# A change to a kernel

A Trainium2 kernel in raw Bass. Each change is traced through the code before it is run; then its result is given, and at the end why.

## The inputs

From the reference program:

~~~python
kernel_name = 'mk_lm_tower_d1_tok_ids4096_r4_ade688'
~~~

The reference program's inputs, by name, type and shape:

~~~text
x: int32 [16, 512]
L0_tok_W: float32 [1024, 4100]
L0_tok_b: float32 [1024]
L0_attn_Win: float32 [128, 1024]
L0_attn_bin: float32 [128]
L0_attn_ln1_w: float32 [4, 128]
L0_attn_ln1_b: float32 [4, 128]
L0_attn_phz_re: float32 [4, 128]
L0_attn_phz_im: float32 [4, 128]
L0_attn_lc_re: float32 [4, 128]
L0_attn_lc_im: float32 [4, 128]
L0_attn_sc_lin: float32 [4, 128]
L0_attn_ln2_w: float32 [4, 128]
L0_attn_ln2_b: float32 [4, 128]
L0_attn_W1: float32 [4, 512, 128]
L0_attn_b1: float32 [4, 512]
L0_attn_W2: float32 [4, 128, 512]
L0_attn_b2: float32 [4, 128]
L0_attn_lnl_w: float32 [128]
L0_attn_lnl_b: float32 [128]
L0_attn_Wout: float32 [1024, 128]
L0_attn_bout: float32 [1024]
L0_ffn_W: float32 [1024, 1024]
L0_ffn_bias: float32 [1024]
L0_ffn_A: float32 [16, 16, 1024]
L0_ffn_Bf: float32 [16, 1024, 16]
L0_ffn_coeffs: float32 [16]
L0_ffn_scales: float32 [16]
~~~

## The kernel

This version passes the check below. Parts that the changes do not touch are left out, as marked.

~~~python
import concourse.bass as bass
from concourse import mybir
from contextlib import ExitStack
P = 128
ABSMAX = bass.bass_isa.ReduceOp.absmax
VOCAB, DIM, DFF, DEPTH = 1024, 128, 512, 4
NSEQ, SEQ = 16, 512
ORDER = 4
EXP = 16 * 16
TILES = NSEQ * SEQ // P
TPS = SEQ // P
# ... lines 12 to 17 stand in the diff
ZUP = 256.0
# ... lines 19 to 27 left out
E, T = 0, 1
GATHERS = [
# ... lines 30 to 34 left out
    [[(4, 1)], [(5, 0), (3, 3), (4, 2)]],
# ... lines 36 to 62 stand in the diff
    [[], [(0, 0), (1, 0), (2, 0), (3, 0)]],
# ... lines 64 to 68 left out
]
# ... lines 70 to 85 stand in the diff
    HV = VOCAB // 2
    VC = VOCAB // P
    FC = DFF // P
    KC = EXP // P
    ctx = ExitStack()
    with ctx:
        def sb(name, shape, dt=f32):
            return ctx.enter_context(nc.sbuf_tensor(name, shape, dt))
        def pb(name, shape, dt=f32):
            return ctx.enter_context(nc.psum_tensor(name, shape, dt))
        def sem(name):
            return ctx.enter_context(nc.semaphore(name))
# ... lines 98 to 103 stand in the diff
        w1l = sb("w1l", [P, DEPTH * DFF], f16)
        w2 = sb("w2", [P, DEPTH, FC, DIM])
# ... lines 106 to 108 left out
        cosT = sb("cosT", [P, DEPTH, SEQ])
        sinT = sb("sinT", [P, DEPTH, SEQ])
# ... lines 111 to 113 left out
        G = sb("G", [P, RING, WIDE])
        h = [sb("hA", [P, TPS, DIM]), sb("hB", [P, TPS, DIM])]
        conv = sb("conv", [P, 6, SEQ])
# ... lines 117 to 121 left out
        fg = sb("fg", [P, FC, SEQ])
        fy = sb("fy", [P, SEQ])
        lzn = sb("lzn", [P, SEQ])
# ... lines 125 to 127 left out
        tokb_row = sb("tokb_row", [P, WIDE])
# ... lines 129 to 139 left out
        TC = pb("TC", [P, SEQ])
        TF = pb("TF", [P, SEQ])
        F1 = [pb("F1a", [P, SEQ]), pb("F1b", [P, SEQ])]
        FO = pb("FO", [P, VOCAB])
        FW = pb("FW", [P, VOCAB])
# ... lines 145 to 150 stand in the diff
        win_sb = conv[:, 4:6, :].rearrange("p a b -> p (a b)")
        winT = ezT[0][:, :, :].rearrange("p a b -> p (a b)").bitcast(f32).rearrange("p (v d) -> p v d", v=VC)
# ... lines 153 to 159 stand in the diff
        wof = bias_row
        weff = we[:, :, :, :].rearrange("p v h o -> p (v h o)").bitcast(f32).rearrange("p (v o) -> p v o", v=VC)
        wsum = [FO, FW]
        def S(n, w=DEPTH):
            return sm[:, n:n + w]
        mag2, mag, rad, inv, cs1, sn1, t1, t2, t3, u0r, u0i = (S(4 * n) for n in range(11))
        cm, sm_ = S(44), S(48)
        wmax, wsc, wds = S(52, 3), S(56, 3), S(60, 3)
        bp4, lw = S(64, 1), S(66, 2)
        wmaxp = S(70, 3)
        stw, mvw = S(74, 12), S(86, 2)
# ... lines 171 to 176 stand in the diff
            sem(n) for n in ("par_in", "idx_in", "rows_in", "win_in", "w1_in", "wo_in", "w2_in",
# ... lines 178 to 189 stand in the diff
            "win_centred", "win_transposed", "win_t_copied", "bp_product", "bp_done"))
        s_ptp, s_pte, s_ptt, s_ptr = (sem(n) for n in (
            "ptab_product", "ptab_evacuated", "ptab_turned", "ptab_rows"))
# ... lines 193 to 199 stand in the diff
        s_g = [sem("gathered_sum%d" % n) for n in range(STEPS)]
        s_gp = [sem("gathered_projected%d" % n) for n in range(STEPS)]
        s_dT, s_dc, s_dp = sem("direct_turned"), sem("direct_copied"), sem("direct_product")
        s_one = sem("constant_rows")
# ... lines 204 to 206 left out
        f_st, f_mv, f_ve, f_rs, f_z, f_zT, f_zh, f_zl, f_f1, f_g, f_f2, f_y, f_yT, f_h = (sem("ffn_" + n) for n in (
            "stats", "meanvar", "vareps", "rstd", "z", "zT", "zh", "zl", "f1", "g", "f2", "y", "yT", "h"))
# ... lines 209 to 213 left out
        s_out = [sem("out_dma0"), sem("out_dma1")]
        s_out_b = sem("out_dma_second_half")
        def after(eng, s, v):
            if not (isinstance(v, int) and v <= 0):
                eng.wait_ge(s, v)
        def held(eng, v):
            return v if isinstance(v, int) else eng.to_reg(v)
        class Round:
# ... lines 222 to 233 left out
            def tiles(self, plan):
# ... lines 235 to 241 stand in the diff
                if self.n == 0:
                    return self.tiles(EARLY_PROJECTED[k][part])
                return self.tiles(LATE_PROJECTED[part]) if self.n == 1 and k == 0 else []
# ... lines 245 to 251 stand in the diff
            def ffn_first(self, k):
# ... lines 253 to 263 left out
        def _(sp):
# ... lines 265 to 272 left out
            sp.dma_start(par[:, :], cols).then_inc(s_par, 16)
            sp.dma_start(win_sb, win).then_inc(s_win, 16)
            sp.dma_start(bin_row[:, :], bin_.partition_broadcast(P)).then_inc(s_rows, 16)
            sp.dma_start(w1f, w1t).then_inc(s_w1, 16)
# ... lines 277 to 283 stand in the diff
            sp.dma_start(w2[:, :, :, :], w2t).then_inc(s_w2, 16)
            for b in range(2, 8):
                block_in(b)
            sp.wait_ge(s_lo, 2)
            sp.dma_start(bias_row, ffn_bias.partition_broadcast(P)).then_inc(s_bf, 16)
            sp.wait_ge(s_dp, STEPS * 2)
            sp.wait_ge(s_ptt, 9)
            sp.dma_start(la, lora_a).then_inc(s_lora, 16)
# ... lines 292 to 299 stand in the diff
            for v in range(0, VC, 2):
                sp.dma_start(weff[:, v:v + 2, :], ffn_wt[:, v:v + 2, :]).then_inc(s_weff, 16)
# ... lines 302 to 312 left out
            sp.wait_ge(s_out[0], 16 * TILES // 2)
            sp.wait_ge(s_out[1], 16 * TILES // 2)
            sp.wait_ge(s_out_b, 16 * TILES)
# ... lines 316 to 342 stand in the diff
                pool.wait_ge(s_ptd[1], 16 * min((last + 1) // 2, 4))
                if last == 8:
# ... lines 345 to 374 stand in the diff
# ... lines 375 to 380 left out
            def body(r):
                p = r.p
                for k in range(STEPS):
                    def gathers(part):
                        for t, q in r.early_tokens(k, part):
# ... lines 386 to 396 stand in the diff
# ... lines 397 to 401 left out
                    if r.ffn(k) and not r.ffn_first(k) and not (r.first and k == 1):
                        rstd("f", TPS, f_mv, f_ve, f_rs, STEPS * p + k - 1)
# ... lines 404 to 413 stand in the diff
                        pool.wait_ge(c_x, u + 1)
                        after(pool, c_y, u)
                        nc.gpsimd.tensor_tensor(cxc, cx, cosT[:, L, :], ALU.mult).then_inc(c_rot, 1)
                        nc.gpsimd.tensor_tensor(cxs, cx, sinT[:, L, :], ALU.mult).then_inc(c_rot, 1)
# ... lines 418 to 428 stand in the diff
                    for t in r.stats_at(k):
                        if not (k == 0 and t % STEPS == STEPS - 1):
                            rstd("i", 1, i_mv, i_ve, i_rs, t, t % STEPS)
# ... lines 432 to 446 stand in the diff
                    act.wait_ge(s_dT, n + 1)
                    after(act, s_dp, n - 1)
                    nc.scalar.activation(GT[n % 2], F1[n % 2][:, :], ACT.Copy).then_inc(s_dc, 1)
            def high(dst, src, n):
                nc.scalar.activation(dst, src, ACT.Identity, scale=wsc[:, n:n + 1]).then_inc(s_hi, 1)
            def rows_copied(b):
# ... lines 453 to 470 stand in the diff
                act.wait_ge(s_ptp, 2 * b + 2)
                if b >= 2:
                    act.wait_ge(s_ptt, b - 1)
                nc.scalar.activation(ptT[b % 2][:, 0:n], FO[:, HV * (b % 2):HV * (b % 2) + n], ACT.Identity, bias=bp4).then_inc(s_pte, 1)
                if b >= 1:
                    rows_copied(b - 1)
                if b == 8:
                    rows_copied(8)
            def weights_high():
                act.wait_ge(s_scaled, 1)
# ... lines 481 to 490 stand in the diff
                act.wait_ge(s_scaled, 3)
                nc.scalar.activation(we[:, LORA_ORDER[i], 0, :], wsum[i % 2][:, :], ACT.Identity, scale=wsc[:, 0:1]).then_inc(s_whi, 1)
            def body(r):
                p = r.p
                for k in range(STEPS):
                    u, uf, tau, L, Lf = STEPS * p + k, STEPS * p + k - 1, STEPS * (p - 1) + k, k // 2, (k - 1) % STEPS // 2
                    def x_conv():
                        act.wait_ge(c_zT, u + 1)
                        after(act, c_yT, u)
                        nc.scalar.activation(cx, TC[:, :], ACT.Silu, bias=pcol("ln1_b", L), scale=pcol("ln1_w", L)).then_inc(c_x, 1)
# ... lines 501 to 508 stand in the diff
                        after(act, f_f1, 4 * uf)
                        nc.scalar.activation(fzh[:, :], TF[:, :], ACT.Copy, scale=ZUP).then_inc(f_zh, 1)
# ... lines 511 to 554 left out
# ... lines 555 to 566 stand in the diff
# ... lines 567 to 570 left out
        def _(pe):
# ... lines 572 to 608 left out
            def table_half(i):
                b, half = i // 2, i % 2
                if b >= 2:
                    pe.wait_ge(s_pte, b - 1)
                if b < 8:
                    n, src = 512, wblk[b % 2][half]
                    pe.wait_ge(s_wblk[b % 2][half], 16 * (b // 2 + 1))
                else:
                    n, src = ROWS - 8 * 512, wtail[:, 4 * half:4 * half + 4, :]
                    pe.wait_ge(s_wt, 16)
                for v in range(4):
                    last = mm(FO[:, HV * (b % 2):HV * (b % 2) + n], winT[:, 4 * half + v, :], src[:, v, :],
                              start=half == 0 and v == 0, stop=half == 1 and v == 3)
                last.then_inc(s_ptp, 1)
                if half == 1 and b >= 1:
                    turn_block(b - 1)
                if i == 17:
                    turn_block(8)
            def direct(s):
# ... lines 628 to 631 left out
                for t in range(TPS):
# ... lines 633 to 638 left out
                    for half in range(2):
                        n = 2 * tile + half
                        pe.wait_ge(s_dc, n + 1)
                        for v in range(4):
# ... lines 643 to 648 stand in the diff
                mm(dst, wh, ah, start=start, stop=False)
                mm(dst, wl, ah, start=False, stop=False)
                return mm(dst, wh, al, start=False, stop=stop)
            def lora(i):
                v, dst = LORA_ORDER[i], wsum[i % 2]
# ... lines 654 to 667 left out
            def body(r):
                p = r.p
                for k in range(STEPS + 1 if r.n == ROUNDS else STEPS):
# ... lines 671 to 735 left out
                    if r.first and k == 1:
# ... lines 737 to 742 stand in the diff
# ... lines 743 to 746 left out
# ... lines 747 to 762 stand in the diff
# ... lines 763 to 765 left out
                    def set_up(part):
                        for i in r.at(HALVES, k, part):
                            table_half(i)
# ... lines 769 to 774 stand in the diff
# ... lines 775 to 804 left out
                    if r.ffn(k) and r.end(k) and k == 0:
# ... lines 806 to 808 left out
                        if dense:
# ... lines 810 to 819 stand in the diff
            V = nc.vector
            done = [0]
            def chain(ins):
                done[0] += 1
# ... lines 824 to 829 stand in the diff
            chain(V.tensor_tensor(t1, pcol("phz_re", 0, 4), pcol("phz_re", 0, 4), ALU.mult))
            chain(V.tensor_tensor(t2, pcol("phz_im", 0, 4), pcol("phz_im", 0, 4), ALU.mult))
            V.tensor_tensor(mag2, t1, t2, ALU.add).then_inc(s_dv, 1)
# ... lines 833 to 836 left out
            V.tensor_scalar(win_sb, win_sb, mvw[:, 0:1], None, ALU.subtract).then_inc(s_winc, 1)
            dve.wait_ge(s_const, 2)
            chain(V.tensor_scalar(nsel, ident[:, 0:1].to_broadcast([P, P]), -1.0, None, ALU.mult))
# ... lines 840 to 847 stand in the diff
                for L in range(DEPTH):
                    chain(V.tensor_scalar(w1f[:, DFF * L:DFF * L + DFF], w1f[:, DFF * L:DFF * L + DFF], pcol("ln2_w", L), None, ALU.mult))
                V.tensor_reduce(wmaxp[:, 1:2], w1f, AX.X, ALU.max, apply_absolute_value=True).then_inc(s_max, 1)
# ... lines 851 to 853 left out
                V.tensor_reduce(wmaxp[:, 2:3], wof, AX.X, ALU.max, apply_absolute_value=True).then_inc(s_max, 1)
            def weights_low():
                dve.wait_ge(s_hi, 1)
# ... lines 857 to 865 stand in the diff
                chain(V.tensor_scalar(wsc[:, n:n + 1], wsc[:, n:n + 1], WUP, None, ALU.mult))
                V.nop().then_inc(s_scaled, 1)
# ... lines 868 to 886 left out
            chain(V.tensor_tensor(t3, t1, t2, ALU.add))
# ... lines 888 to 914 stand in the diff
# ... lines 915 to 942 left out
            def body(r):
                p = r.p
                for k in range(r.steps()):
# ... lines 946 to 979 left out
                    def ffn_sum():
                        dve.wait_ge(f_yT, uf + 1)
                        V.tensor_tensor(fy[:, :] if Lf == DEPTH - 1 else flat(hf), flat(hf), TF[:, :], ALU.add).then_inc(f_h, 1)
                    if r.ffn_first(k):
                        z_ffn()
# ... lines 985 to 990 stand in the diff
                    if layers and k < 2:
# ... lines 992 to 994 left out
                        else:
                            for t in range(TPS * v, TPS * v + TPS):
# ... lines 997 to 1002 stand in the diff
                            slot = TPS * k + t
# ... lines 1004 to 1093 left out
                    def largest_dense():
                        dve.wait_ge(s_weff, 16 * VC // 2)
                        for q in range(VC // 2):
# ... lines 1097 to 1103 stand in the diff
                        chain(V.tensor_tensor(wmax[:, 0:1], t1[:, 0:1], bmax, ALU.max))
# ... lines 1105 to 1134 left out
                            tile_stats(t)
# ... lines 1136 to 1143 stand in the diff
                            lora_sum(i)
# ... lines 1145 to 1152 left out
                        if r.ffn_first(k):
# ... lines 1154 to 1162 stand in the diff
                            end_low()
# ... lines 1164 to 1172 left out
                        if r.first and k == 4:
# ... lines 1174 to 1179 stand in the diff
                            lora_low(i)
# ... lines 1181 to 1183 left out
def kernel(x, L0_tok_W, L0_tok_b, L0_attn_Win, L0_attn_bin, L0_attn_ln1_w, L0_attn_ln1_b, L0_attn_phz_re,
# ... lines 1185 to 1216 left out
    nc = bacc.Bacc("TRN2", target_bir_lowering=False, num_devices=1)
# ... lines 1218 to 1224 stand in the diff
~~~

## The check

Each version is built for the chip and then run in the instruction-level simulator with its race detector on. The run must end, and the outputs must be finite and agree with the reference within bounds. A version can fail by a data race, a semaphore race, a deadlock, NaN or inf, wrong values, a read of memory that it has not written, or a refusal by the build. The simulator fills memory that was never written with NaN and refuses most reads of bytes that still belong to an earlier tile.

## Change 1, to the kernel above

~~~diff
--- before.py
+++ after.py
@@ -12,6 +12,7 @@
 STEPS = 2 * TPS
 ROUNDS = NSEQ // 2
 ROWS = ORDER * (VOCAB + 1)
+HALF = ROWS // 2
 WIDE = VOCAB + DIM
 RING = 2 * STEPS
 EPS = 1e-5
@@ -36,27 +37,16 @@
     [[(5, 1)], [(6, 0), (4, 3), (5, 2), (6, 1)]],
     [[(5, 3)], [(7, 0), (6, 2), (7, 1), (6, 3)]],
 ]
-GATHERS_SECOND = [
-    [[], []],
-    [[], []],
-    [[(0, 0)], [(1, 0), (2, 0), (0, 1)]],
-    [[(1, 1)], [(3, 0), (0, 2), (2, 1), (1, 2)]],
-    [[(0, 3)], [(4, 0), (1, 3), (2, 2), (3, 1)]],
-    [[(2, 3)], [(5, 0), (4, 1), (3, 2), (5, 1)]],
-    [[(3, 3)], [(6, 0), (4, 2), (5, 2), (6, 1)]],
-    [[(4, 3)], [(7, 0), (5, 3), (6, 2), (7, 1), (6, 3)]],
-]
 EARLY_TOKENS = [
-    [[], [(0, 0), (1, 0), (2, 0), (3, 0)]],
-    [[(0, 2)], [(1, 2), (2, 2), (3, 2)]],
-    [[(0, 3)], [(1, 3), (2, 3), (3, 3)]],
+    [[], [(0, 0), (1, 0)]],
+    [[(2, 0)], [(3, 0), (0, 1), (1, 1), (2, 1), (3, 1), (0, 2), (1, 2)]],
+    [[(2, 2)], [(3, 2), (0, 3), (1, 3), (2, 3), (3, 3)]],
     [[(4, 0)], [(5, 0), (6, 0), (7, 0)]],
     [[(4, 1)], [(5, 1), (6, 1), (7, 1)]],
     [[(4, 2)], [(5, 2), (6, 2), (7, 2)]],
     [[(4, 3)], [(5, 3), (6, 3), (7, 3)]],
     [[], []],
 ]
-EARLY_AHEAD = [(0, 1), (1, 1), (2, 1), (3, 1)]
 EARLY_PROJECTED = [
     [[], []],
     [[], []],
@@ -70,16 +60,16 @@
 LATE_PROJECTED = [[(-4, 3)], [(-3, 3), (-2, 3), (-1, 3)]]
 STATS = [[-2, -1], [], [], [0], [1], [2], [3], [4, 5]]
 STATS_FIRST = [[], [], [], [0, 1], [2, 3], [], [], [4, 5]]
-STATS_SECOND = [[-2, -1], [], [], [], [], [0, 1], [2], [3, 4]]
-STATS_THIRD = [[-3, -2, -1]]
-HALVES = {2: ([10], [11], [12, 13]), 3: ([14], [15], [16, 17])}
-BLOCKS = {2: [5, 6], 3: [7, 8]}
+HALVES = {0: ([0, 1], [], [2, 3]), 1: ([4, 5], [], [6, 7]), 2: ([8], [9], [10, 11]), 3: ([12], [13], [14, 15, 16, 17])}
+BLOCKS = {2: [4, 5], 3: [6, 7, 8]}
+COPIES = {(0, 5): 3, (0, 6): 3, (0, 7): 2, (1, 1): 2, (1, 2): 2, (1, 3): 2, (1, 4): 2}
+COPY_ORDER = [(q, n) for q in (2, 3, 0, 1) for n in range(4)]
 LORA = {5: ([], [0], [1]), 6: ([], [2], [3]), 7: ([4, 5], [6], [7])}
 LORA_EARLY = {6: [0, 1], 7: [4, 5]}
 LORA_LATE = {6: [2, 3], 7: [6, 7]}
 LORA_ORDER = [1, 2, 3, 4, 5, 6, 7, 0]
 def program(nc, idx, tok_wt, tok_w, cols, tok_b, win, bin_, w1t, w2t, woutt, bout, ffn_wt, ffn_bias,
-            lora_a, lora_bt, out, ptab, comb):
+            lora_a, lora_bt, out, ptab, comb_lo, comb_hi):
     f32, f16, bf16, i32 = mybir.dt.float32, mybir.dt.float16, mybir.dt.bfloat16, mybir.dt.int32
     u32 = mybir.dt.uint32
     ALU, ACT, AX = mybir.AluOpType, mybir.ActivationFunctionType, mybir.AxisListType
@@ -98,6 +88,7 @@
         ident = sb("ident", [P, P])
         par = sb("par", [P, PWIDTH])
         idx_sb = sb("idx_sb", [P, TILES, ORDER], i32)
+        idx_hi = sb("idx_hi", [P, TILES, ORDER // 2], i32)
         eps_t = sb("eps_t", [P, TPS])
         mhalf = sb("mhalf", [P, TPS])
         w1h = sb("w1h", [P, DEPTH * DFF], f16)
@@ -145,6 +136,7 @@
         wblk = [[we[:, 4 * b + 2 * n:4 * b + 2 * n + 2, :, :].rearrange("p a b c -> p (a b c)").bitcast(f32).rearrange("p (v j) -> p v j", v=4)
                  for n in range(2)] for b in range(2)]
         wtail = sb("wtail", [P, VC, ORDER])
+        dg = sb("dg", [P, 4])
         GT = [AR[:, HV * n:HV * n + HV] for n in range(2)]
         ptT = [AR[:, VOCAB + HV * n:VOCAB + HV * n + HV] for n in range(2)]
         pt_rows = [AR[:, 2 * VOCAB + HV * n:2 * VOCAB + HV * n + HV].rearrange("p (t d) -> p t d", t=4) for n in range(2)]
@@ -153,7 +145,8 @@
         w1f = w2[:, :, :, :].rearrange("p a b c -> p (a b c)")
         la = AR[:, 0:2 * VOCAB].rearrange("p (k i) -> p k i", k=KC)
         lb = [AR[:, 2 * VOCAB:3 * VOCAB], ezT[1][:, :, :].rearrange("p a b -> p (a b)").bitcast(f32)]
-        tmp = [conv[:, 2 * n:2 * n + 2, :].rearrange("p a b -> p (a b)").rearrange("p (l m) -> p l m", l=DEPTH) for n in range(2)]
+        tmp = [fg[:, 2 * n:2 * n + 2, :].rearrange("p a b -> p (a b)") for n in range(2)]
+        tmp_late = [lb[1][:, HV * n:HV * n + HV] for n in range(2)]
         nsel, mix = oh[:, 0:P], oh[:, P:2 * P]
         bout_row = ezT[1][:, :, :].rearrange("p a b -> p (a b)").bitcast(f32)
         bias_row = lz[:, :, :].rearrange("p a b -> p (a b)").bitcast(f32)
@@ -171,6 +164,7 @@
         t4 = S(88)
         dmax, dmaxp, wpart = S(92, 3), S(96, 3), S(100, 4)
         bmax = S(104, 1)
+        cm2, sm2 = S(108), S(112)
         def pcol(name, n=0, w=1):
             return par[:, PCOLS[name][0] + n:PCOLS[name][0] + n + w]
         s_par, s_idx, s_rows, s_win, s_w1, s_wo, s_w2, s_weff, s_lora, s_bo = (
@@ -178,12 +172,15 @@
                              "ffnw_in", "lora_in", "bout_in"))
         s_wblk = [[sem("wblk_in%d%d" % (b, n)) for n in range(2)] for b in range(2)]
         s_tb, s_bf, s_wt = sem("tok_b_in"), sem("ffn_bias_in"), sem("wblk_tail_in")
-        s_cw, s_cp = sem("comb_rows_copied"), [sem("comb_products_out0"), sem("comb_products_out1")]
+        s_cw = [sem("comb_rows_copied%d" % q) for q in range(ORDER)]
+        s_mT, s_md, s_mo, s_mx = (sem(n) for n in ("max_turned", "max_diagonal", "max_spread", "max_known"))
+        s_cp = [sem("comb_products_out0"), sem("comb_products_out1")]
         s_const = sem("consts")
         s_idx2 = sem("idx_offset")
         s_dv = sem("dve_setup")
         s_lo_chain = sem("vector_setup_chain")
         s_pl = sem("pool_setup")
+        s_turns = sem("late_cos_sin")
         s_rad = sem("radius")
         s_pmag = sem("magnitude")
         s_winc, s_winp, s_winT, s_bpp, s_bp = (sem(n) for n in (
@@ -193,7 +190,7 @@
         s_ptd = [sem("ptab_out0"), sem("ptab_out1")]
         s_ptl = sem("ptab_out_last")
         s_b1m, s_bom, s_lom = sem("b1_product"), sem("bo_product"), sem("lora_product")
-        s_lbs, s_lad, s_max, s_red = sem("lora_b_weighted"), sem("lora_added"), sem("wmax_part"), sem("wmax_all")
+        s_lbs, s_lad, s_max = sem("lora_b_weighted"), sem("lora_added"), sem("wmax_part")
         s_hi, s_lo, s_whi, s_wlo = sem("w_hi"), sem("w_lo"), sem("dense_hi"), sem("dense_lo")
         s_fill = sem("g_filled")
         s_scaled = sem("w_scale")
@@ -235,7 +232,7 @@
                 got = [(STEPS * (self.n + 1) + j, q) for j, q in plan]
                 return [(t, q) for t, q in got if t < TILES]
             def gathers(self, k, part):
-                return [] if self.n == 0 else self.tiles((GATHERS_SECOND if self.n == 1 else GATHERS)[k][part])
+                return [] if self.n == 0 else self.tiles(GATHERS[k][part])
             def early_tokens(self, k, part):
                 return self.tiles(EARLY_TOKENS[k][part]) if self.n == 0 else []
             def early_projected(self, k, part):
@@ -245,7 +242,7 @@
             def stats_at(self, k):
                 if k >= STEPS:
                     return []
-                plan = (STATS_FIRST if self.n == 0 else STATS_SECOND if self.n == 1 else STATS_THIRD if self.n == 2 and k == 0 else STATS)[k]
+                plan = (STATS_FIRST if self.n == 0 else STATS)[k]
                 return [t for t in (STEPS * (self.n + 1) + j for j in plan) if t < TILES]
             def last(self, k):
                 return k < 2 and self.n >= 1
@@ -277,7 +274,7 @@
             sp.dma_start(wof, woutt).then_inc(s_wo, 16)
             sp.dma_start(bout_row, bout.partition_broadcast(P)).then_inc(s_bo, 16)
             sp.dma_start(wtail[:, :, :], tokv[:, :, 8 * 512:ROWS]).then_inc(s_wt, 16)
-            sp.wait_ge(s_g[TPS - 1], 16 * (ORDER - 1))
+            sp.wait_ge(s_g[STEPS - 1], 16)
             block_in(0)
             block_in(1)
             sp.wait_ge(s_lo, 1)
@@ -292,8 +289,9 @@
             for b in range(2):
                 sp.wait_ge(s_ptd[b], 64)
             sp.wait_ge(s_ptl, 16)
-            sp.wait_ge(s_cp[0], 16 * 5)
+            sp.wait_ge(s_cp[0], 16 * 7)
             sp.wait_ge(s_cp[1], 16 * 4)
+            sp.wait_ge(s_turns, 2)
             for q in range(KC):
                 sp.dma_start(lb[q], lora_bt[:, q, :]).then_inc(s_lora, 16)
             sp.wait_ge(s_ptp, 16)
@@ -316,27 +314,29 @@
             for b in range(2):
                 sp.wait_ge(s_ptd[b], 64)
             sp.wait_ge(s_ptl, 16)
-            sp.wait_ge(s_cp[0], 16 * 5)
+            sp.wait_ge(s_cp[0], 16 * 7)
             sp.wait_ge(s_cp[1], 16 * 4)
-            sp.wait_ge(s_cw, 16 * ORDER)
+            for q in range(ORDER):
+                sp.wait_ge(s_cw[q], 64)
         @block.gpsimd
         def _(pool):
             nc.gpsimd.memset(ident[:, :], 0.0).then_inc(s_pl, 1)
             nc.gpsimd.memset(eps_t[:, :], EPS)
             nc.gpsimd.memset(lzn[:, :], 1.0)
             nc.gpsimd.memset(tokb_row[:, VOCAB:WIDE], 0.0).then_inc(s_one, 1)
+            nc.gpsimd.memset(wmaxp, 0.0)
             nc.gpsimd.memset(mhalf[:, :], -0.5).then_inc(s_const, 1)
             pool.wait_ge(s_pl, 1)
             nc.gpsimd.affine_select(out=ident[:, :], in_=ident[:, :], compare_op=ALU.not_equal, fill=1.0, base=0,
                                     pattern=[[-1, P]], channel_multiplier=1).then_inc(s_const, 1)
-            def gather(dst, table, t, q, done):
-                nc.gpsimd.indirect_dma_start(dst, None, table, bass.IndirectOffsetOnAxis(ap=idx_sb[:, t, q:q + 1].bitcast(u32), axis=0),
+            def gather(dst, table, rows, done):
+                nc.gpsimd.indirect_dma_start(dst, None, table, bass.IndirectOffsetOnAxis(ap=rows.bitcast(u32), axis=0),
                                              compute_op=ALU.add).then_inc(done, 16)
             def tokens(t, q):
                 if q == 0:
                     pool.wait_ge(s_fill, t + 1)
                 after(pool, s_g[t % STEPS], 64 * (t // STEPS) + 16 * q)
-                gather(G[:, t % RING, 0:VOCAB], tok_wt, t, q, s_g[t % STEPS])
+                gather(G[:, t % RING, 0:VOCAB], tok_wt, idx_sb[:, t, q:q + 1], s_g[t % STEPS])
             def projected(t, q):
                 last = ((q + 1) * (VOCAB + 1) - 1) // 512
                 pool.wait_ge(s_ptd[0], 16 * min(last // 2 + 1, 4))
@@ -345,30 +345,33 @@
                     pool.wait_ge(s_ptl, 16)
                 if q == 0:
                     pool.wait_ge(s_fill, t + 1)
-                after(pool, s_gp[t % STEPS], 16 * q)
-                gather(G[:, t % RING, VOCAB:WIDE], ptab[0:(q + 1) * (VOCAB + 1), :], t, q, s_gp[t % STEPS])
+                after(pool, s_gp[t % STEPS], 64 * (t // STEPS - 1) + 16 * q)
+                gather(G[:, t % RING, VOCAB:WIDE], ptab[0:(q + 1) * (VOCAB + 1), :], idx_sb[:, t, q:q + 1], s_gp[t % STEPS])
             def whole(t, q):
                 if q == 0:
                     pool.wait_ge(s_fill, t + 1)
-                    pool.wait_ge(s_cw, 16 * ORDER)
-                    pool.wait_ge(s_cp[0], 16 * 5)
-                    pool.wait_ge(s_cp[1], 16 * 4)
+                for n in (0, 1) if q < 2 else (2, 3):
+                    pool.wait_ge(s_cw[n], 64)
+                pool.wait_ge(s_cp[0], 16 * 7)
+                pool.wait_ge(s_cp[1], 16 * 4)
+                if t < 3 * STEPS:
+                    pool.wait_ge(s_gp[t % STEPS], 64 + 32)
                 after(pool, s_g[t % STEPS], 64 * (t // STEPS) + 16 * q)
-                gather(G[:, t % RING, :], comb, t, q, s_g[t % STEPS])
+                if q < 2:
+                    gather(G[:, t % RING, :], comb_lo, idx_sb[:, t, q:q + 1], s_g[t % STEPS])
+                else:
+                    gather(G[:, t % RING, :], comb_hi, idx_hi[:, t, q - 2:q - 1], s_g[t % STEPS])
             nc.gpsimd.memset(t4, 0.5).then_inc(s_pl, 1)
             pool.wait_ge(s_pl, 2)
             pool.wait_ge(s_dv, 1)
             nc.gpsimd.tensor_tensor(mag, mag2, t4, ALU.pow).then_inc(s_pmag, 1)
-            pool.wait_ge(s_idx2, 4)
+            pool.wait_ge(s_idx2, 6)
             def rstd(n, tiles, mvsem, vesem, rssem, v, at=0):
                 q = slice(at, at + tiles)
                 pool.wait_ge(mvsem, v + 1)
                 nc.gpsimd.tensor_tensor(ve[n][:, q], mv[n][:, q, 1], eps_t[:, 0:tiles], ALU.add).then_inc(vesem, 1)
                 pool.wait_ge(vesem, v + 1)
                 nc.gpsimd.tensor_tensor(rs[n][:, q], ve[n][:, q], mhalf[:, 0:tiles], ALU.pow).then_inc(rssem, 1)
-            def largest_all(n, dst, src):
-                pool.wait_ge(s_max, n)
-                nc.gpsimd.partition_all_reduce(dst, src, P, ABSMAX).then_inc(s_red, 1)
             for q in range(ORDER):
                 for t in range(TPS):
                     tokens(t, q)
@@ -386,11 +389,20 @@
                             tokens(t, q)
                         for t, q in r.early_projected(k, part):
                             projected(t, q)
+                        if part == T and r.n == 1:
+                            for t, q in r.gathers(k, E):
+                                if q < 2 and t >= 2 * STEPS:
+                                    projected(t, q)
                         for t, q in r.gathers(k, part):
-                            whole(t, q)
+                            if t < 2 * STEPS:
+                                continue
+                            if t < 3 * STEPS and q < 2:
+                                tokens(t, q)
+                                if part == T:
+                                    projected(t, q)
+                            else:
+                                whole(t, q)
                     if r.first and k == 1:
-                        for t, q in r.tiles(EARLY_AHEAD):
-                            tokens(t, q)
                         for t in range(TPS, STEPS):
                             rstd("i", 1, i_mv, i_ve, i_rs, t, t)
                     if k == 1:
@@ -404,10 +416,8 @@
                     if r.last(k):
                         rstd("l", TPS, l_mv, l_ve, l_rs, 2 * (p - 1) + k)
                     if r.first and k == 0:
-                        for t in range(TPS, STEPS):
+                        for t in (4, 5):
                             tokens(t, 2)
-                    if r.first and k == 6:
-                        largest_all(3, dmax, dmaxp)
                     gathers(E)
                     if r.layers:
                         u, L = STEPS * p + k, k // 2
@@ -418,11 +428,11 @@
                     if r.end(k):
                         rstd("e", 1, e_mv, e_ve, e_rs, STEPS * (p - 1) + k)
                     if r.first and k == 0:
-                        for n in range(2):
-                            largest_all(n + 1, wmax[:, n + 1:n + 2], wmaxp[:, n + 1:n + 2])
-                        for t in range(TPS, STEPS):
+                        for t, q in ((6, 2), (7, 2), (4, 3), (5, 3)):
+                            tokens(t, q)
+                        rstd("f", TPS, f_mv, f_ve, f_rs, 0)
+                        for t in (6, 7):
                             tokens(t, 3)
-                        rstd("f", TPS, f_mv, f_ve, f_rs, 0)
                     gathers(T)
                     if r.ffn_first(k + 1) and k == 0:
                         rstd("f", TPS, f_mv, f_ve, f_rs, STEPS * p + k)
@@ -432,15 +442,17 @@
             rounds(pool, body)
         @block.scalar
         def _(act):
+            def fill(slot):
+                nc.scalar.activation(G[:, slot, :], tokb_row[:, :], ACT.Copy).then_inc(s_fill, 1)
+            act.wait_ge(s_tb, 16)
+            act.wait_ge(s_one, 1)
+            for t in range(TPS):
+                fill(t)
             act.wait_ge(s_winp, 1)
             nc.scalar.activation(winT.rearrange("p v d -> p (v d)"), FO[:, :], ACT.Copy).then_inc(s_winT, 1)
             act.wait_ge(s_pmag, 1)
             nc.scalar.activation(rad, mag, ACT.Tanh).then_inc(s_rad, 1)
-            def fill(slot):
-                nc.scalar.activation(G[:, slot, :], tokb_row[:, :], ACT.Copy).then_inc(s_fill, 1)
-            act.wait_ge(s_tb, 16)
-            act.wait_ge(s_one, 1)
-            for t in range(RING):
+            for t in range(TPS, RING):
                 fill(t)
             def direct_copied(s):
                 for n in range(STEPS * s, STEPS * s + STEPS):
@@ -453,18 +465,25 @@
                 act.wait_ge(s_ptt, b + 1)
                 if b >= 2:
                     act.wait_ge(s_ptd[b % 2], 16 * (b // 2))
-                    act.wait_ge(s_cp[b % 2], 16 * (b // 2))
+                    act.wait_ge(s_cp[b % 2], 16 * (b // 2 + (2 if b in (6, 8) else 0)))
                 w = ROWS - 8 * 512
                 if b < 8:
                     nc.scalar.activation(pt_rows[b % 2].rearrange("p t d -> p (t d)"), FW[:, HV * (b % 2):HV * (b % 2) + HV], ACT.Copy).then_inc(s_ptr, 1)
                     act.wait_ge(s_ptr, b + 1)
                     nc.scalar.dma_start(ptab[512 * b:512 * b + 512, :].rearrange("(t p) d -> p t d", p=P), pt_rows[b % 2]).then_inc(s_ptd[b % 2], 16)
-                    nc.scalar.dma_start(comb[512 * b:512 * b + 512, VOCAB:WIDE].rearrange("(t p) d -> p t d", p=P), pt_rows[b % 2]).then_inc(s_cp[b % 2], 16)
+                    if b < 4:
+                        nc.scalar.dma_start(comb_lo[512 * b:512 * b + 512, VOCAB:WIDE].rearrange("(t p) d -> p t d", p=P), pt_rows[b % 2]).then_inc(s_cp[b % 2], 16)
+                    elif b == 4:
+                        nc.scalar.dma_start(comb_lo[4 * 512:HALF, VOCAB:WIDE], pt_rows[0][0:2, 0, :]).then_inc(s_cp[0], 16)
+                        nc.scalar.dma_start(comb_hi[0:P - 2, VOCAB:WIDE], pt_rows[0][2:P, 0, :]).then_inc(s_cp[0], 16)
+                        nc.scalar.dma_start(comb_hi[P - 2:4 * P - 2, VOCAB:WIDE].rearrange("(t p) d -> p t d", p=P), pt_rows[0][:, 1:4, :]).then_inc(s_cp[0], 16)
+                    else:
+                        nc.scalar.dma_start(comb_hi[512 * b - HALF:512 * b + 512 - HALF, VOCAB:WIDE].rearrange("(t p) d -> p t d", p=P), pt_rows[b % 2]).then_inc(s_cp[b % 2], 16)
                 else:
                     nc.scalar.activation(pt_rows[0][0:w, 0, :], FW[0:w, 0:P], ACT.Copy).then_inc(s_ptr, 1)
                     act.wait_ge(s_ptr, 9)
                     nc.scalar.dma_start(ptab[8 * 512:ROWS, :], pt_rows[0][0:w, 0, :]).then_inc(s_ptl, 16)
-                    nc.scalar.dma_start(comb[8 * 512:ROWS, VOCAB:WIDE], pt_rows[0][0:w, 0, :]).then_inc(s_cp[0], 16)
+                    nc.scalar.dma_start(comb_hi[8 * 512 - HALF:HALF, VOCAB:WIDE], pt_rows[0][0:w, 0, :]).then_inc(s_cp[0], 16)
             def table_block(b):
                 n = 512 if b < 8 else ROWS - 8 * 512
                 act.wait_ge(s_bp, 1)
@@ -481,10 +500,14 @@
                 high(w1h[:, :], w1f, 1)
                 act.wait_ge(s_scaled, 2)
                 high(woh[:, :], wof, 2)
+            copied = iter(COPY_ORDER)
             def copy_rows():
-                for q in range(ORDER):
-                    nc.scalar.dma_start(comb[(VOCAB + 1) * q:(VOCAB + 1) * (q + 1), 0:VOCAB],
-                                        tok_wt[(VOCAB + 1) * q:(VOCAB + 1) * (q + 1), :]).then_inc(s_cw, 16)
+                q, n = next(copied)
+                rows = slice((VOCAB + 1) * q + 256 * n, (VOCAB + 1) * q + (256 * n + 256 if n < 3 else VOCAB + 1))
+                if q < 2:
+                    nc.scalar.dma_start(comb_lo[rows, 0:VOCAB], tok_wt[rows, :]).then_inc(s_cw[q], 16)
+                else:
+                    nc.scalar.dma_start(comb_hi[rows.start - HALF:rows.stop - HALF, 0:VOCAB], tok_wt[rows, :]).then_inc(s_cw[q], 16)
             direct_copied(0)
             def dense_high(i):
                 act.wait_ge(s_lad, i + 1)
@@ -501,8 +524,8 @@
                     if r.layers and not r.ffn_first(k) and not (r.first and k == 1):
                         x_conv()
                     if r.first and k == 0:
+                        weights_high()
                         table_block(0)
-                        weights_high()
                         table_block(1)
                     if r.ffn(k):
                         act.wait_ge(f_zT, uf + 1)
@@ -555,12 +578,11 @@
                     for b in r.at(BLOCKS, k):
                         table_block(b)
                     if r.first and k == 1:
+                        direct_copied(1)
+                        x_conv()
                         table_block(2)
                         table_block(3)
-                        direct_copied(1)
-                        x_conv()
-                        table_block(4)
-                    if r.first and k == 4:
+                    for n in range(COPIES.get((r.n, k), 0)):
                         copy_rows()
                     for i in r.at(LORA_LATE, k):
                         dense_high(i)
@@ -643,6 +665,11 @@
                             last = mm(TC[:, P * t:P * t + P], GT[half][:, P * v:P * v + P], winT[:, 4 * half + v, :],
                                       start=half == 0 and v == 0, stop=half == 1 and v == 3)
                         last.then_inc(s_dp, 1)
+            def turn_max(src):
+                nc.tensor.transpose(F1[0][0:3, 0:P], src, ident[:, :]).then_inc(s_mT, 1)
+            def spread_max(n):
+                pe.wait_ge(s_md, n)
+                mm(F1[1][:, 0:3], lzn[0:3, 0:P], dg[0:3, 0:3], start=True, stop=True).then_inc(s_mo, 1)
             bias_products()
             direct(0)
             def split3(dst, wh, wl, ah, al, start, stop):
@@ -737,6 +764,7 @@
                         z_ffn()
                         pe.wait_ge(s_w2, 16)
                         pe.wait_ge(f_zl, uf + 1)
+                        pe.wait_ge(s_mx, 1)
                         up(0)
                         up(1)
                         up(2)
@@ -747,16 +775,15 @@
                         down(3).then_inc(f_f2, 1)
                         pe.wait_ge(f_y, uf + 1)
                         turn(TF, fy, TPS).then_inc(f_yT, 1)
-                        for i in range(4, 8):
-                            table_half(i)
                         direct(1)
                     if dense and r.last(k):
                         end_half(0, 0, VC if r.ffn_first(k) else VC // 2)
                     if r.layers:
                         z_conv()
-                    if r.first and k < 2:
-                        table_half(8 * k)
-                        table_half(8 * k + 1)
+                    if r.first and k == 0:
+                        pe.wait_ge(s_max, 2)
+                        turn_max(wmaxp)
+                        spread_max(1)
                     if r.ffn(k) and not r.ffn_first(k) and not (r.first and k == 1):
                         z_ffn()
                     if dense and not r.ffn_first(k):
@@ -769,6 +796,8 @@
                         for i in r.at(LORA, k, part):
                             lora(i)
                     set_up(0)
+                    if r.first and k == 6:
+                        pe.wait_ge(s_mx, 2)
                     if r.ffn(k) and not (r.first and k == 1):
                         pe.wait_ge(f_zl, uf + 1)
                         up(0)
@@ -810,10 +839,11 @@
                             end_half(1, 3)
                     elif dense:
                         end_half(1, 1)
-                    if r.first and k == 0:
-                        table_half(2)
-                        table_half(3)
                     set_up(2)
+                    if r.first and k == 5:
+                        pe.wait_ge(s_max, 3)
+                        turn_max(dmaxp)
+                        spread_max(2)
             rounds(pe, body)
         @block.vector
         def _(dve):
@@ -824,6 +854,8 @@
                 ins.then_inc(s_lo_chain, 1)
                 dve.wait_ge(s_lo_chain, done[0])
             dve.wait_ge(s_idx, 16)
+            for k in range(ORDER // 2):
+                V.tensor_scalar(idx_hi[:, :, k], idx_sb[:, :, ORDER // 2 + k], float(k * (VOCAB + 1)), None, ALU.add).then_inc(s_idx2, 1)
             for k in range(ORDER):
                 V.tensor_scalar(idx_sb[:, :, k], idx_sb[:, :, k], float(k * (VOCAB + 1)), None, ALU.add).then_inc(s_idx2, 1)
             dve.wait_ge(s_par, 16)
@@ -840,8 +872,6 @@
             chain(V.tensor_scalar(mix, ident[:, :], pcol("lnl_w"), None, ALU.mult))
             chain(V.scalar_tensor_tensor(out=mix, in0=nsel, scalar=pcol("lnl_w"), in1=mix, op0=ALU.mult, op1=ALU.add))
             V.tensor_copy(mix[:, 0:1], pcol("lnl_b")).then_inc(s_dv, 2)
-            dve.wait_ge(s_bpp, 1)
-            V.tensor_scalar(bp4, TC[:, 0:1], 0.25, None, ALU.mult).then_inc(s_bp, 1)
             def weights_prepared():
                 dve.wait_ge(s_b1m, 1)
                 chain(V.tensor_tensor(b1p[:, :], TF[:, 0:DEPTH * FC], pcol("b1", 0, DEPTH * FC), ALU.add))
@@ -857,9 +887,14 @@
                 V.scalar_tensor_tensor(out=w1l[:, :], in0=w1f, scalar=wsc[:, 1:2], in1=w1h[:, :], op0=ALU.mult, op1=ALU.subtract).then_inc(s_lo, 1)
                 dve.wait_ge(s_hi, 2)
                 V.scalar_tensor_tensor(out=wol[:, :], in0=wof, scalar=wsc[:, 2:3], in1=woh[:, :], op0=ALU.mult, op1=ALU.subtract).then_inc(s_lo, 1)
+            def largest_known(n, dst):
+                dve.wait_ge(s_mT, n)
+                chain(V.tensor_reduce(dg[0:3, 3:4], F1[0][0:3, 0:P], AX.X, ALU.max))
+                V.tensor_scalar(dg[0:3, 0:3], ident[0:3, 0:3], dg[0:3, 3:4], None, ALU.mult).then_inc(s_md, 1)
+                dve.wait_ge(s_mo, n)
+                chain(V.tensor_copy(dst, F1[1][:, 0:3]))
+                V.nop().then_inc(s_mx, 1)
             def scale(n):
-                if n > 0:
-                    dve.wait_ge(s_red, n)
                 chain(V.tensor_scalar(wmax[:, n:n + 1], wmax[:, n:n + 1], 1e-30, None, ALU.max))
                 chain(V.tensor_scalar(wds[:, n:n + 1], wmax[:, n:n + 1], 1.0 / (WUP * ZUP), None, ALU.mult))
                 chain(V.reciprocal(wsc[:, n:n + 1], wmax[:, n:n + 1]))
@@ -888,27 +923,36 @@
             chain(V.tensor_scalar(u0i, t3, -1.0, None, ALU.mult))
             chain(V.memset(cosT[:, :, 0:1], 1.0))
             chain(V.memset(sinT[:, :, 0:1], 0.0))
-            m = 1
-            while m < SEQ:
-                c4 = cm.rearrange("p (l o) -> p l o", o=1).to_broadcast([P, DEPTH, m])
-                s4 = sm_.rearrange("p (l o) -> p l o", o=1).to_broadcast([P, DEPTH, m])
-                C0, S0 = cosT[:, :, 0:m], sinT[:, :, 0:m]
-                chain(V.tensor_tensor(tmp[0][:, :, 0:m], C0, c4, ALU.mult))
-                chain(V.tensor_tensor(tmp[1][:, :, 0:m], S0, s4, ALU.mult))
-                chain(V.tensor_tensor(cosT[:, :, m:2 * m], tmp[0][:, :, 0:m], tmp[1][:, :, 0:m], ALU.subtract))
-                chain(V.tensor_tensor(tmp[0][:, :, 0:m], S0, c4, ALU.mult))
-                chain(V.tensor_tensor(tmp[1][:, :, 0:m], C0, s4, ALU.mult))
-                chain(V.tensor_tensor(sinT[:, :, m:2 * m], tmp[0][:, :, 0:m], tmp[1][:, :, 0:m], ALU.add))
-                chain(V.tensor_tensor(t1, cm, cm, ALU.mult))
-                chain(V.tensor_tensor(t2, sm_, sm_, ALU.mult))
-                chain(V.tensor_tensor(t3, cm, sm_, ALU.mult))
+            def doubled(m, c, s, lo, hi):
+                c4 = c[:, lo:hi].rearrange("p (l o) -> p l o", o=1).to_broadcast([P, hi - lo, m])
+                s4 = s[:, lo:hi].rearrange("p (l o) -> p l o", o=1).to_broadcast([P, hi - lo, m])
+                C0, S0 = cosT[:, lo:hi, 0:m], sinT[:, lo:hi, 0:m]
+                u, w = (a[:, 0:(hi - lo) * m].rearrange("p (l m) -> p l m", m=m) for a in (tmp if lo == 0 else tmp_late))
+                chain(V.tensor_tensor(u, C0, c4, ALU.mult))
+                chain(V.tensor_tensor(w, S0, s4, ALU.mult))
+                chain(V.tensor_tensor(cosT[:, lo:hi, m:2 * m], u, w, ALU.subtract))
+                chain(V.tensor_tensor(u, S0, c4, ALU.mult))
+                chain(V.tensor_tensor(w, C0, s4, ALU.mult))
+                chain(V.tensor_tensor(sinT[:, lo:hi, m:2 * m], u, w, ALU.add))
+            def squared(c, s, c_out, s_out):
+                chain(V.tensor_tensor(t1, c, c, ALU.mult))
+                chain(V.tensor_tensor(t2, s, s, ALU.mult))
+                chain(V.tensor_tensor(t3, c, s, ALU.mult))
                 chain(V.tensor_tensor(cs1, t1, t2, ALU.subtract))
                 chain(V.tensor_tensor(sn1, t1, t2, ALU.add))
                 chain(V.tensor_scalar(sn1, sn1, -1.0, 2.0, ALU.mult, ALU.add))
-                chain(V.tensor_tensor(cm, cs1, sn1, ALU.mult))
-                chain(V.tensor_scalar(t3, t3, 2.0, None, ALU.mult))
-                chain(V.tensor_tensor(sm_, t3, sn1, ALU.mult))
+                chain(V.tensor_tensor(c_out, cs1, sn1, ALU.mult))
+                chain(V.scalar_tensor_tensor(out=s_out, in0=t3, scalar=2.0, in1=sn1, op0=ALU.mult, op1=ALU.mult))
+            m = 1
+            while m < SEQ // 4:
+                doubled(m, cm, sm_, 0, DEPTH)
+                squared(cm, sm_, cm, sm_)
                 m *= 2
+            doubled(SEQ // 4, cm, sm_, 0, 1)
+            squared(cm, sm_, cm2, sm2)
+            doubled(SEQ // 2, cm2, sm2, 0, 1)
+            dve.wait_ge(s_bpp, 1)
+            V.tensor_scalar(bp4, TC[:, 0:1], 0.25, None, ALU.mult).then_inc(s_bp, 1)
             dve.wait_ge(s_rad, 1)
             dve.wait_ge(s_rows, 16)
             def norm_stats(n, src, tiles, width, s_stat, s_mean, v):
@@ -985,6 +1029,8 @@
                     if r.first and k == 1:
                         z_ffn()
                         low_halves(True, False)
+                        doubled(SEQ // 4, cm, sm_, 1, DEPTH)
+                        doubled(SEQ // 2, cm2, sm2, 1, 2)
                         ffn_sum()
                         for t in range(TPS, STEPS):
                             tile_stats(t)
@@ -997,6 +1043,8 @@
                                 dve.wait_ge(s_g[t % STEPS], 64 * (t // STEPS + 1))
                                 if r.n == 1:
                                     dve.wait_ge(s_gp[t % STEPS], 64)
+                                elif r.n == 2:
+                                    dve.wait_ge(s_gp[t % STEPS], 64 + 32)
                         dve.wait_ge(i_rs, TPS * v + TPS)
                         after(dve, f_h, u - 1)
                         for t in range(TPS):
@@ -1097,7 +1145,6 @@
                             chain(V.tensor_reduce(wpart[:, q:q + 1], weff[:, 2 * q:2 * q + 2, :], AX.XY, ALU.max, apply_absolute_value=True))
                         V.tensor_reduce(dmaxp[:, 0:1], wpart, AX.X, ALU.max, apply_absolute_value=True).then_inc(s_max, 1)
                     def dense_scale():
-                        dve.wait_ge(s_red, 3)
                         chain(V.tensor_tensor(t1[:, 0:1], dmax[:, 1:2], dmax[:, 2:3], ALU.mult))
                         chain(V.tensor_scalar(t1[:, 0:1], t1[:, 0:1], float(EXP), None, ALU.mult))
                         chain(V.scalar_tensor_tensor(out=t1[:, 0:1], in0=dmax[:, 0:1], scalar=2.0, in1=t1[:, 0:1], op0=ALU.mult, op1=ALU.add))
@@ -1136,8 +1183,14 @@
                     else:
                         if end:
                             end_sum()
+                        if r.first and k in (2, 3):
+                            doubled(SEQ // 2, cm2, sm2, k, k + 1)
+                            V.nop().then_inc(s_turns, 1)
                         if r.first and k == 0:
                             weights_prepared()
+                            largest_known(1, wmax)
+                            scale(1)
+                            scale(2)
                         if r.first and k == 6:
                             dense_scale()
                         for i in r.at(LORA_EARLY, k):
@@ -1154,9 +1207,6 @@
                             low_halves(False, True)
                         if layers:
                             back()
-                        if r.first and k == 0:
-                            scale(1)
-                            scale(2)
                         for t in r.stats_at(k):
                             tile_stats(t)
                         if end:
@@ -1174,6 +1224,7 @@
                             largest_lora()
                         if r.first and k == 5:
                             largest_dense()
+                            largest_known(2, dmax)
                         for i in r.at(LORA_LATE, k):
                             lora_sum(i)
                         for i in r.at(LORA_LATE, k):
@@ -1218,7 +1269,8 @@
     args = [nc.dram_tensor(n, v.shape, mybir.dt.from_np(v.dtype), kind="ExternalInput").ap() for n, v in arrays.items()]
     out = nc.dram_tensor("out", (NSEQ * SEQ, VOCAB), mybir.dt.float32, kind="ExternalOutput").ap()
     ptab = nc.dram_tensor("ptab", (ROWS, DIM), mybir.dt.float32, kind="Internal").ap()
-    comb = nc.dram_tensor("comb", (ROWS, WIDE), mybir.dt.float32, kind="Internal").ap()
-    program(nc, *args, out, ptab, comb)
+    comb_lo = nc.dram_tensor("comb_lo", (HALF, WIDE), mybir.dt.float32, kind="Internal").ap()
+    comb_hi = nc.dram_tensor("comb_hi", (HALF, WIDE), mybir.dt.float32, kind="Internal").ap()
+    program(nc, *args, out, ptab, comb_lo, comb_hi)
     r = run_bass_kernel_spmd(nc, [arrays], core_ids=[0])
     return r.results[0]["out"].reshape(NSEQ, SEQ, VOCAB)
~~~

### Trace

1. The diff, in order.
- `HALF` = 2050. `GATHERS_SECOND`, `EARLY_AHEAD`, `STATS_SECOND` and `STATS_THIRD` go; `EARLY_TOKENS`, `HALVES` and `BLOCKS` change; `COPIES` and `COPY_ORDER` are new.
- `comb` splits into `comb_lo` and `comb_hi`; `idx_hi` and `dg` are new.
- `tmp` moves to `fg`; `tmp_late` lies on `lb[1]` (ezT[1]); `cm2, sm2` are S(108), S(112).
- Semaphores: `s_cw` is one per `q`; `s_mT, s_md, s_mo, s_mx, s_turns` are new; `s_red` goes.
- SP waits change. Pool gets `wmaxp` memset, new gather routes and token order, and loses the partition reductions.
- ACT: four fills move ahead, `weights_high` goes before `table_block(0)`, copies go in pieces.
- PE: `turn_max`/`spread_max` on F1. DVE: `idx_hi`, late `bp4`, `largest_known`, split cos/sin doubling.

2. Do the `comb` rows tile exactly? Block 4 covers rows 2048..2559. Rows 2048 and 2049 go to `comb_lo[2048:2050]`. Partitions 2..127 of t=0 are rows 2050..2175, to `comb_hi[0:126]`. t=1..3 are rows 2176..2559, to `[126:510]`. Block 5 starts at 2560-2050 = 510, and block 8 covers 2046..2050. In `copy_rows`, q=1, n=3 gives 1793..2050 and q=2 starts at comb_hi 0. COPIES sums to 3+3+2+8 = 16, so each `s_cw[q]` reaches 64.

3. `s_cp[0]` counts: blocks 0 and 2 give 32, block 4 adds 48 for 80, block 6 gives 96, block 8 gives 112. ACT waits: b=4 for 32, b=6 for 16*(3+2) = 80, b=8 for 16*(4+2) = 96. SP and Pool wait for 112. Each is a full total, so no partial completion can meet it. `s_cp[1]`: b=7 waits 48, end 64. These agree.

4. Index rows. `idx_hi` reads columns 2 and 3 of `idx_sb` before the in-place offsets, with offsets 0 and 1025 as `comb_hi` needs. Four plus two increments match `wait_ge(s_idx2, 6)`. The later in-place write follows an earlier read in VectorE's program order, with no wait between them. The counts are closed.

5. Round 1 gathers, t = 16..23. q<2 goes by `tokens` plus `projected`; for t=16, `s_gp[0]` waits 64*(2-1)+0 = 64, then 80. For t=8 the expression gives 0, as before. q=2 goes by `whole`, which waits `s_gp` >= 96 and `s_g` >= 128+32, so the accumulating DMA over all of WIDE follows both narrower ones. Could `whole` precede `projected` of an E entry? At index 6, E is (5,1) and T is (5,2); the T pass first issues `projected` for the E entries. Index 7's E is (5,3), later. q=3 waits for q=2. Tiles below 16 are skipped, having been served by the early plans. The first rows of `GATHERS` are left out, and so is `tile_stats`; a full `s_g` count in any case follows the 96 wait.

6. Token coverage in round 0: j=0..3 each receive q=0..3 across rows 0 to 2 in ascending q; j=4..7 are unchanged. Tile 4..7 q=2 and q=3 are all issued in k=0. `tokens(6,3)` now follows `rstd("f", ...)`, whose statistics belong to the first sequence. No return dependency appears.

7. Does the new table schedule deadlock? k=0 runs halves 0..3, k=1 4..7, k=2 8..11, k=3 12..17. Half 6 needs `s_pte` 2, from block 1 at k=0. Half 8 needs 3, half 10 needs 4, both from k=1. Half 12 needs 5 and half 14 needs 6, from k=2. Half 16 needs 7: ACT block 6 needs `s_ptp` 14 and `s_ptt` 5, both met. Block 7 needs `s_ptp` 16 and turn 6 from half 15. Block 8 needs `s_ptp` 18, given by half 17 before its final turns. The chain advances. `direct(1)` on PE meets `direct_copied(1)`, now ahead of blocks 2 and 3 on ACT.

8. The maximum path at k=0. DVE: `weights_prepared` raises `s_max` to 2, then waits `s_mT`. PE: after `z_conv` waits `s_max` 2, transposes `wmaxp` to F1[0][0:3, 0:128]. Column 0 was memset by Pool before the mhalf memset that raises `s_const`, so it is no unwritten read. DVE reduces and forms diag in `dg`, then `s_md`; PE multiplies ones [3,128] by `dg` [3,3], giving each maximum on 128 partitions. `lzn` holds 1.0 from the Pool memset; the "last" path that its name suggests needs `self.n >= 1`. ACT's `weights_high` waits for `s_scaled`, which needs neither ACT's later work nor `back()`. No cycle.

9. F1 hazards. `direct(0)` waits `s_dc` for each copy, so ACT's reads ended. PE's first `up` waits `s_mx` 1 after both DVE reads. At k=5 the transpose comes after that step's `down`, which takes Silu outputs of F1; k=6 `up` waits `s_mx` 2. DVE's second write of `dg` follows `s_mo` 1. By the Trainium skill's PSUM page, bank collisions need simultaneous engines; these waits exclude it.

10. Cos/sin. m runs 1..64, leaving cm for 128; `doubled(128, cm)` and `doubled(256, cm2)` reach 512 for layer 0. Layer 1 finishes at k=1 and is read at k=2; layer 2 at k=2 is read at k=4; layer 3 at k=3 is read at k=6. Each finish precedes the DVE work that leads through zT to `c_x`. Scratch needs 3*128 = 384 of 512 columns late, 256 of 1024 early. `tmp_late` shares ezT[1] with `bout_row`, loaded before; `weights_prepared` at k=0 comes first. SP loads `lb[1]` only after `s_turns` 2. Whether anything hidden aliases `fg` at setup is in left-out lines.

11. `bp4` moves later on DVE. ACT still waits `s_bp`; what protects TC in `direct` is left out, but the semaphore is unchanged. The declaration of `sm`, which must hold 116 columns, is also left out.

12. The riskiest new access is the `whole` accumulate into a slot partly filled by narrower gathers; `pool.wait_ge(s_gp[t % STEPS], 64 + 32)` and the `s_g` wait after it close it. All traced counts agree, and the residual doubt lies in hidden aliases and the width of `sm`. The forecast is a pass.

Verdict before the run: it passes the check (chance of passing: 77 in 100).

### Result

The version passed the check. It also gave the right result on a Trainium2 chip.

## Why change 1 passed

A near version failed with a data race:

~~~text
RaceCondition: Single-core race (core 0)
WRITE(fg) without proper synchronization with prior op WRITE(fg) which is DVE instruction #225, but this WRITE is only synchronized with DVE instructions through #224.
Prior Instruction I-14126 : DVE TensorTensor out=[dt.float32@fg_set+256:[[2048, 128], [256, 3], [1, 128]]] in=[dt.float32@cosT_set+512:[[2048, 128], [512, 3], [1, 128]], dt.float32@sm_set+45:[[128, 128], [1, 3], [0, 128]]] op=AluOpType.mult  update:S[vector_setup_chain]++1
[cut]
~~~

From that version to this one (the hunks that bear on the fault; 12 others are left out):

~~~diff
--- before.py
+++ after.py
@@ -144,5 +146,6 @@
         la = AR[:, 0:2 * VOCAB].rearrange("p (k i) -> p k i", k=KC)
         lb = [AR[:, 2 * VOCAB:3 * VOCAB], ezT[1][:, :, :].rearrange("p a b -> p (a b)").bitcast(f32)]
-        tmp = [fg[:, 2 * n:2 * n + 2, :].rearrange("p a b -> p (a b)").rearrange("p (l m) -> p l m", l=DEPTH) for n in range(2)]
+        tmp = [fg[:, 2 * n:2 * n + 2, :].rearrange("p a b -> p (a b)") for n in range(2)]
+        tmp_late = [lb[1][:, HV * n:HV * n + HV] for n in range(2)]
         nsel, mix = oh[:, 0:P], oh[:, P:2 * P]
         bout_row = ezT[1][:, :, :].rearrange("p a b -> p (a b)").bitcast(f32)
@@ -178,4 +181,5 @@
         s_lo_chain = sem("vector_setup_chain")
         s_pl = sem("pool_setup")
+        s_turns = sem("late_cos_sin")
         s_rad = sem("radius")
         s_pmag = sem("magnitude")
@@ -286,6 +290,7 @@
                 sp.wait_ge(s_ptd[b], 64)
             sp.wait_ge(s_ptl, 16)
-            sp.wait_ge(s_cp[0], 16 * 5)
+            sp.wait_ge(s_cp[0], 16 * 7)
             sp.wait_ge(s_cp[1], 16 * 4)
+            sp.wait_ge(s_turns, 2)
             for q in range(KC):
                 sp.dma_start(lb[q], lora_bt[:, q, :]).then_inc(s_lora, 16)
@@ -907,5 +928,5 @@
                 s4 = s[:, lo:hi].rearrange("p (l o) -> p l o", o=1).to_broadcast([P, hi - lo, m])
                 C0, S0 = cosT[:, lo:hi, 0:m], sinT[:, lo:hi, 0:m]
-                u, w = tmp[0][:, lo:hi, 0:m], tmp[1][:, lo:hi, 0:m]
+                u, w = (a[:, 0:(hi - lo) * m].rearrange("p (l m) -> p l m", m=m) for a in (tmp if lo == 0 else tmp_late))
                 chain(V.tensor_tensor(u, C0, c4, ALU.mult))
                 chain(V.tensor_tensor(w, S0, s4, ALU.mult))
@@ -1010,5 +1031,5 @@
                         low_halves(True, False)
                         doubled(SEQ // 4, cm, sm_, 1, DEPTH)
-                        doubled(SEQ // 2, cm2, sm2, 1, DEPTH)
+                        doubled(SEQ // 2, cm2, sm2, 1, 2)
                         ffn_sum()
                         for t in range(TPS, STEPS):
@@ -1163,4 +1184,7 @@
                         if end:
                             end_sum()
+                        if r.first and k in (2, 3):
+                            doubled(SEQ // 2, cm2, sm2, k, k + 1)
+                            V.nop().then_inc(s_turns, 1)
                         if r.first and k == 0:
                             weights_prepared()
~~~

The late cos/sin doubling is where the near version broke. In the near version `doubled(SEQ // 4, cm, sm_, 1, DEPTH)` ran at `r.first and k == 1` with `tmp[0][:, lo:hi, 0:m]` as scratch. The prior write in the message matches its first multiply: `fg_set+256`, three layers of 128 columns, reading `cosT_set+512` and `sm_set+45` (S(44) plus lo = 1). It follows `low_halves(True, False)`. The later writer of `fg` is cut. It is likely the FFN activation on ACT, released through the low halves and `up`, hence synchronized only through DVE #224.

The rule comes from the message: a write must be ordered behind every prior write of the same bytes. This version takes `tmp if lo == 0 else tmp_late`. The late scratch is in `lb[1]`, so it no longer touches `fg`. Each half holds 512 columns. Three layers of 128 need 384, but three of 256 would need 768, so the last doubling is done one layer at a time.

`lb[1]` shares bytes with `bout_row`, which is loaded before. `sp.wait_ge(s_turns, 2)` holds the LoRA load of `lb[1]` until the k = 2 and k = 3 doublings end. The chained waits stand before each `V.nop()`, so the increment follows completed work. The effect of removing that wait was not run.

The trace in hindsight. The forecast was right. Step 10 decided it: it sized the late scratch at 384 of 512 columns and named `s_turns` 2 as the guard of `lb[1]`. It did not ask why the late scratch is kept off `fg`, whose next writer raced in the near version. Step 12 instead ranked the `whole` gather as riskiest, while the race in the near version was on `fg`.

The recount gives 16 copy pieces, `s_cp[0]` at 112 and `s_g` at 160 for tile 16, q = 2.

Steps 5, 9, 10 and 11 leaned on left-out lines: `tile_stats`, the k = 5 `down`, aliases of `fg`, the guard of `TC` and the width of `sm`. The pass settles these doubts for the simulator.

To carry over. When setup arithmetic moves into the main loop, list who next writes its scratch buffer and through which semaphore that writer is released; an increment issued before the moved work does not cover it. For the new scratch, check its size per call and the wait that holds the next load into it.
